# Per-tap semaphore ordering for the spatial and temporal convolutions, a staged top-k index buffer, and separated waits on ScalarE and VectorE

A Trainium2 kernel in raw Bass, reviewed for correctness before it was run.

## The reference

~~~python
import numpy as np
import jax
import jax.numpy as jnp
def _softmax(x, axis=-1):
    return jax.nn.softmax(x, axis=axis)
def _gelu(x):
    return jax.nn.gelu(x, approximate=True)
def _silu(x):
    return jax.nn.silu(x)
def _sigmoid(x):
    return jax.nn.sigmoid(x)
def _layernorm(x, axis=-1, eps=1e-5):
    m = jnp.mean(x, axis=axis, keepdims=True)
    v = jnp.var(x, axis=axis, keepdims=True)
    return (x - m) / jnp.sqrt(v + eps)
def _scatter_add(tgt, idx, src, axis=0):
    return tgt.at[idx].add(src)
def _segment_sum(src, seg, n):
    return jax.ops.segment_sum(src, seg, n)
kernel_name = 'mk_conv_seq_d1_conv_nchw16_5d5294'
def setup_inputs(seed: int = 0):
    np.random.seed(seed)
    _w = jnp.asarray
    def _rec_inputs():
        import jax
        import jax.numpy as jnp
        _gk = jax.random.key(seed)
        x = -0.0001266 + 0.9999 * jax.random.normal(jax.random.fold_in(_gk, 1), (16, 16, 197, 768), jnp.float32)
        return x
    x = _rec_inputs()
    def _L0_conv_setup():
        import math
        import jax
        import jax.numpy as jnp
        import numpy as np
        from jax import lax
        HEADS = 4
        TOPK = 8
        def _gelu(x):
            return jax.nn.gelu(x, approximate=False)
        def _ln(x, g, b, eps=1e-05):
            m = x.mean(-1, keepdims=True)
            v = ((x - m) ** 2).mean(-1, keepdims=True)
            return (x - m) * lax.rsqrt(v + eps) * g + b
        key = jax.random.key(seed)
        ks = jax.random.split(key, 16)
        B, T, N, C, A = (16, 16, 196, 768, 192)
        def w(k, shape, s=0.02):
            return jax.random.normal(k, shape, jnp.float32) * s
        return dict(x=w(ks[0], (B, T, N + 1, C), 1.0), down_w=w(ks[1], (A, C)), down_b=jnp.zeros((A,), jnp.float32), ldw_w=w(ks[2], (A, 1, 3, 3), 0.1), lpw_w=w(ks[3], (A, A), 0.05), lnorm_g=jnp.ones((A,), jnp.float32), lnorm_b=jnp.zeros((A,), jnp.float32), tdw_w=w(ks[4], (A, 1, 3), 0.1), tpw_w=w(ks[5], (A, A), 0.05), tmlp_w1=w(ks[6], (2 * A, A), 0.05), tmlp_b1=jnp.zeros((2 * A,), jnp.float32), tmlp_w2=w(ks[7], (A, 2 * A), 0.05), tmlp_b2=jnp.zeros((A,), jnp.float32), tnorm_g=jnp.ones((A,), jnp.float32), tnorm_b=jnp.zeros((A,), jnp.float32), attn_in_w=w(ks[8], (3 * A, A), 0.05), attn_in_b=jnp.zeros((3 * A,), jnp.float32), attn_out_w=w(ks[9], (A, A), 0.05), attn_out_b=jnp.zeros((A,), jnp.float32), aproj_w=w(ks[10], (A, A), 0.05), aproj_b=jnp.zeros((A,), jnp.float32), anorm_g=jnp.ones((A,), jnp.float32), anorm_b=jnp.zeros((A,), jnp.float32), gate_w1=w(ks[11], (A, 2 * A), 0.05), gate_b1=jnp.zeros((A,), jnp.float32), gate_w2=w(ks[12], (3 * A, A), 0.05), gate_b2=jnp.zeros((3 * A,), jnp.float32), up_w=w(ks[13], (C, A), 0.02), up_b=jnp.zeros((C,), jnp.float32), cls_w=w(ks[14], (C, A), 0.02), cls_b=jnp.zeros((C,), jnp.float32))
    _L0_conv_all = _L0_conv_setup()
    _L0_conv_in = {k: v for k, v in _L0_conv_all.items() if k in ('down_w', 'down_b', 'ldw_w', 'lpw_w', 'lnorm_g', 'lnorm_b', 'tdw_w', 'tpw_w', 'tmlp_w1', 'tmlp_b1', 'tmlp_w2', 'tmlp_b2', 'tnorm_g', 'tnorm_b', 'attn_in_w', 'attn_in_b', 'attn_out_w', 'attn_out_b', 'aproj_w', 'aproj_b', 'anorm_g', 'anorm_b', 'gate_w1', 'gate_b1', 'gate_w2', 'gate_b2', 'up_w', 'up_b', 'cls_w', 'cls_b', )}
    del _L0_conv_all
    return {
        "x": x,
        "L0_conv_down_w": _L0_conv_in["down_w"],
        "L0_conv_down_b": _L0_conv_in["down_b"],
        "L0_conv_ldw_w": _L0_conv_in["ldw_w"],
        "L0_conv_lpw_w": _L0_conv_in["lpw_w"],
        "L0_conv_lnorm_g": _L0_conv_in["lnorm_g"],
        "L0_conv_lnorm_b": _L0_conv_in["lnorm_b"],
        "L0_conv_tdw_w": _L0_conv_in["tdw_w"],
        "L0_conv_tpw_w": _L0_conv_in["tpw_w"],
        "L0_conv_tmlp_w1": _L0_conv_in["tmlp_w1"],
        "L0_conv_tmlp_b1": _L0_conv_in["tmlp_b1"],
        "L0_conv_tmlp_w2": _L0_conv_in["tmlp_w2"],
        "L0_conv_tmlp_b2": _L0_conv_in["tmlp_b2"],
        "L0_conv_tnorm_g": _L0_conv_in["tnorm_g"],
        "L0_conv_tnorm_b": _L0_conv_in["tnorm_b"],
        "L0_conv_attn_in_w": _L0_conv_in["attn_in_w"],
        "L0_conv_attn_in_b": _L0_conv_in["attn_in_b"],
        "L0_conv_attn_out_w": _L0_conv_in["attn_out_w"],
        "L0_conv_attn_out_b": _L0_conv_in["attn_out_b"],
        "L0_conv_aproj_w": _L0_conv_in["aproj_w"],
        "L0_conv_aproj_b": _L0_conv_in["aproj_b"],
        "L0_conv_anorm_g": _L0_conv_in["anorm_g"],
        "L0_conv_anorm_b": _L0_conv_in["anorm_b"],
        "L0_conv_gate_w1": _L0_conv_in["gate_w1"],
        "L0_conv_gate_b1": _L0_conv_in["gate_b1"],
        "L0_conv_gate_w2": _L0_conv_in["gate_w2"],
        "L0_conv_gate_b2": _L0_conv_in["gate_b2"],
        "L0_conv_up_w": _L0_conv_in["up_w"],
        "L0_conv_up_b": _L0_conv_in["up_b"],
        "L0_conv_cls_w": _L0_conv_in["cls_w"],
        "L0_conv_cls_b": _L0_conv_in["cls_b"],
    }
def reference(x, L0_conv_down_w, L0_conv_down_b, L0_conv_ldw_w, L0_conv_lpw_w, L0_conv_lnorm_g, L0_conv_lnorm_b, L0_conv_tdw_w, L0_conv_tpw_w, L0_conv_tmlp_w1, L0_conv_tmlp_b1, L0_conv_tmlp_w2, L0_conv_tmlp_b2, L0_conv_tnorm_g, L0_conv_tnorm_b, L0_conv_attn_in_w, L0_conv_attn_in_b, L0_conv_attn_out_w, L0_conv_attn_out_b, L0_conv_aproj_w, L0_conv_aproj_b, L0_conv_anorm_g, L0_conv_anorm_b, L0_conv_gate_w1, L0_conv_gate_b1, L0_conv_gate_w2, L0_conv_gate_b2, L0_conv_up_w, L0_conv_up_b, L0_conv_cls_w, L0_conv_cls_b):
    import jax
    import jax.numpy as jnp
    def _L0_conv_ref(x, down_w, down_b, ldw_w, lpw_w, lnorm_g, lnorm_b, tdw_w, tpw_w, tmlp_w1, tmlp_b1, tmlp_w2, tmlp_b2, tnorm_g, tnorm_b, attn_in_w, attn_in_b, attn_out_w, attn_out_b, aproj_w, aproj_b, anorm_g, anorm_b, gate_w1, gate_b1, gate_w2, gate_b2, up_w, up_b, cls_w, cls_b):
        import math
        import jax
        import jax.numpy as jnp
        import numpy as np
        from jax import lax
        HEADS = 4
        TOPK = 8
        def _gelu(x):
            return jax.nn.gelu(x, approximate=False)
        def _ln(x, g, b, eps=1e-05):
            m = x.mean(-1, keepdims=True)
            v = ((x - m) ** 2).mean(-1, keepdims=True)
            return (x - m) * lax.rsqrt(v + eps) * g + b
        cls_tok = x[:, :, :1, :]
        patch = x[:, :, 1:, :]
        b, t, n, _ = patch.shape
        hw = int(math.isqrt(n))
        a = down_w.shape[0]
        ph = jnp.einsum('btnc,ac->btna', patch, down_w) + down_b
        delta = jnp.concatenate([jnp.zeros_like(ph[:, :1]), ph[:, 1:] - ph[:, :-1]], axis=1)
        loc = ph.reshape(b * t, hw, hw, a).transpose(0, 3, 1, 2)
        loc = lax.conv_general_dilated(loc, ldw_w, (1, 1), 'SAME', feature_group_count=a, dimension_numbers=('NCHW', 'OIHW', 'NCHW'))
        loc = _gelu(loc)
        loc = jnp.einsum('bchw,dc->bdhw', loc, lpw_w)
        loc = loc.transpose(0, 2, 3, 1).reshape(b, t, n, a)
        local = _ln(loc, lnorm_g, lnorm_b)
        tr = delta.transpose(0, 2, 3, 1).reshape(b * n, a, t)
        tr = lax.conv_general_dilated(tr, tdw_w, (1,), 'SAME', feature_group_count=a, dimension_numbers=('NCH', 'OIH', 'NCH'))
        tr = _gelu(tr)
        tr = jnp.einsum('nct,dc->ndt', tr, tpw_w)
        tr = tr.reshape(b, n, a, t).transpose(0, 3, 1, 2)
        h1 = _gelu(jnp.einsum('btna,ha->btnh', tr, tmlp_w1) + tmlp_b1)
        tr = jnp.einsum('btnh,ah->btna', h1, tmlp_w2) + tmlp_b2
        transition = _ln(tr, tnorm_g, tnorm_b)
        kk = min(TOPK, n)
        sal = jnp.abs(delta).mean(-1)
        _, idx = lax.top_k(sal, kk)
        bi = jnp.arange(b)[:, None, None]
        ti = jnp.arange(t)[None, :, None]
        anchor = (ph + delta)[bi, ti, idx]
        tok = anchor.transpose(0, 2, 1, 3).reshape(b * kk, t, a)
        qkv = tok @ attn_in_w.T + attn_in_b
        q, k_, v = jnp.split(qkv, 3, axis=-1)
        dh = a // HEADS
        def heads(z):
            return z.reshape(b * kk, t, HEADS, dh).transpose(0, 2, 1, 3)
        q, k_, v = (heads(q), heads(k_), heads(v))
        att = jax.nn.softmax(jnp.einsum('bhqd,bhkd->bhqk', q, k_) / math.sqrt(dh), axis=-1)
        out = jnp.einsum('bhqk,bhkd->bhqd', att, v).transpose(0, 2, 1, 3).reshape(b * kk, t, a)
        out = out @ attn_out_w.T + attn_out_b
        out = out @ aproj_w.T + aproj_b
        anchor_tok = out.reshape(b, kk, t, a).transpose(0, 2, 1, 3)
        anchor_map = jnp.zeros_like(ph).at[bi, ti, idx].add(anchor_tok)
        anchor_map = _ln(anchor_map, anorm_g, anorm_b)
        dp = jnp.abs(delta).mean((1, 2))
        ap = anchor_tok.mean((1, 2))
        g = jnp.concatenate([dp, ap], axis=-1)
        g = _gelu(g @ gate_w1.T + gate_b1) @ gate_w2.T + gate_b2
        gw = jax.nn.softmax(g.reshape(b, 3, a), axis=1)[:, :, None, None, :]
        fused = gw[:, 0] * local + gw[:, 1] * transition + gw[:, 2] * anchor_map
        patch_out = patch + fused @ up_w.T + up_b
        cls_out = cls_tok + fused.mean(2, keepdims=True) @ cls_w.T + cls_b
        return jnp.concatenate([cls_out, patch_out], axis=2)
    def _gn(v, G=8, eps=1e-5):
        B_, C_, H_, W_ = v.shape
        g = v.reshape(B_, G, C_ // G, H_, W_)
        m = jnp.mean(g, axis=(2, 3, 4), keepdims=True)
        s = jnp.var(g, axis=(2, 3, 4), keepdims=True)
        return ((g - m) / jnp.sqrt(s + eps)).reshape(v.shape)
    def _ln_c(v, eps=1e-6):
        m = jnp.mean(v, axis=1, keepdims=True)
        s = jnp.var(v, axis=1, keepdims=True)
        return (v - m) / jnp.sqrt(s + eps)
    def _ln_t(v, eps=1e-5):
        m = jnp.mean(v, axis=-1, keepdims=True)
        s = jnp.var(v, axis=-1, keepdims=True)
        return (v - m) / jnp.sqrt(s + eps)
    def _to_tokens(v):
        B_, C_, H_, W_ = v.shape
        return v.reshape(B_, C_, H_ * W_).transpose(0, 2, 1)
    def _from_tokens(t, like):
        B_, C_, H_, W_ = like.shape
        return t.transpose(0, 2, 1).reshape(B_, C_, H_, W_)
    x = _L0_conv_ref(x, L0_conv_down_w, L0_conv_down_b, L0_conv_ldw_w, L0_conv_lpw_w, L0_conv_lnorm_g, L0_conv_lnorm_b, L0_conv_tdw_w, L0_conv_tpw_w, L0_conv_tmlp_w1, L0_conv_tmlp_b1, L0_conv_tmlp_w2, L0_conv_tmlp_b2, L0_conv_tnorm_g, L0_conv_tnorm_b, L0_conv_attn_in_w, L0_conv_attn_in_b, L0_conv_attn_out_w, L0_conv_attn_out_b, L0_conv_aproj_w, L0_conv_aproj_b, L0_conv_anorm_g, L0_conv_anorm_b, L0_conv_gate_w1, L0_conv_gate_b1, L0_conv_gate_w2, L0_conv_gate_b2, L0_conv_up_w, L0_conv_up_b, L0_conv_cls_w, L0_conv_cls_b)
    return x
_drawn_inputs = setup_inputs
def setup_inputs(seed=0):
    import zlib
    import numpy as np
    out = dict(_drawn_inputs(seed))
    spreads = {'L0_conv_down_b': (0.0, 0.445),
     'L0_conv_lnorm_g': (1.0, 0.6),
     'L0_conv_lnorm_b': (0.0, 0.8),
     'L0_conv_tmlp_b1': (0.0, 0.8),
     'L0_conv_tmlp_b2': (0.0, 0.795),
     'L0_conv_tnorm_g': (1.0, 0.6),
     'L0_conv_tnorm_b': (0.0, 0.8),
     'L0_conv_attn_in_b': (0.0, 0.8),
     'L0_conv_attn_out_b': (0.0, 0.8),
     'L0_conv_aproj_b': (0.0, 0.731),
     'L0_conv_anorm_g': (1.0, 0.6),
     'L0_conv_anorm_b': (0.0, 0.8),
     'L0_conv_gate_b1': (0.0, 2.0),
     'L0_conv_gate_b2': (0.0, 0.71),
     'L0_conv_up_b': (0.0, 0.1),
     'L0_conv_cls_b': (0.0, 0.8)}
    factors = {'L0_conv_tdw_w': 4.527,
     'L0_conv_tpw_w': 4.406,
     'L0_conv_tmlp_w1': 4.426,
     'L0_conv_attn_in_w': 3.529,
     'L0_conv_attn_out_w': 3.438,
     'L0_conv_aproj_w': 3.083,
     'L0_conv_gate_w1': 3.012,
     'L0_conv_cls_w': 8.0}
    for name, (base, spread) in spreads.items():
        noise = np.random.default_rng([zlib.crc32(name.encode()), seed]).standard_normal(out[name].shape)
        drawn = base * np.exp(spread * noise) if base else spread * noise
        out[name] = jnp.asarray(drawn.astype(out[name].dtype))
    for name, factor in factors.items():
        out[name] = (out[name] * factor).astype(out[name].dtype)
    return out
~~~

## The kernel before

This version failed with a data race:

~~~text
RaceCondition: Single-core race (core 0)
READ(CV) without proper synchronization with prior op WRITE(CV) which is DVE instruction #19, but this READ is only synchronized with DVE instructions through #16.
Prior Instruction I-5526 : DVE TensorScalarPtr wait:S[conv_gelu]>=0 out=[dt.float32@CV_set:[[900, 96], [15, 29], [1, 14]]] in=[dt.float32@PH_set:[[1836, 96], [15, 29], [1, 14]], dt.float32@VA_set+28:[[52, 96], [1, 1]]] op0=AluOpType.mult reverse0=False op1=AluOpType.bypass reverse1=False apply_transpose=False is_tensor_scalar_addr=False is_scalar_tensor_tensor=False is_tensor_tensor_scan=False negate_second_output=False 
Current Instruction I-5528 : DVE TensorScalarPtr out=[dt.float32@CV_set:[[900, 96], [15, 29], [1, 14]]] in=[dt.float32@PH_set+1:[[1836, 96], [15, 29], [1, 14]], dt.float32@VA_set+29:[[52, 96], [1, 1]], dt.float32@CV_set:[[900, 96], [15, 29], [1, 14]]] op0=AluOpType.mult reverse0=False op1=AluOpType.add reverse1=False apply_transpose=False is_tensor_scalar_addr=False is_scalar_tensor_tensor=True is_tensor_tensor_scan=False negate_second_output=False 
~~~

Parts that the change does not touch are left out, as marked.

~~~python
from contextlib import ExitStack
import concourse.bass as bass
from concourse import mybir
F32 = mybir.dt.float32
U32 = mybir.dt.uint32
ACT = mybir.ActivationFunctionType
ALU = mybir.AluOpType
AX = mybir.AxisListType
B, T, SIDE, C, A = 16, 16, 14, 768, 192
HW = SIDE * SIDE
PT = 2 * HW
HA = A // 2
KC = C // 128
PAIRS = T // 2
NPAIR = B * PAIRS
HID = 2 * A
KH = HID // 128
TOPK, HEADS = 8, 4
DH = A // HEADS
NANC = T * TOPK
EPS = 1e-5
PITCH = SIDE + 1
FP = PITCH * PITCH
GUARD = PITCH + 1
ROWS = 2 * SIDE + 1
SPAN = ROWS * PITCH
# ... lines 27 to 40 left out
NSETUP = 2 * A + 2 * HID
CHAIN = {
# ... lines 43 to 52 left out
def build(nc, xp, xcls, wdown, w96, wsetup, wcls, w2, aout, v96, v48, v128, consts, out, outcls):
    ds = bass.ds
    with ExitStack() as ctx:
        def sb(name, shape, dt=F32):
            return ctx.enter_context(nc.sbuf_tensor(name, shape, dt))
        def sem(name):
            return ctx.enter_context(nc.semaphore(name))
        WD = sb("WD", [128, KC, A])
        W = sb("W", [HA, NW96])
        W1P = sb("W1P", [HA, 2, HID])
        W2 = sb("W2", [128, KH, A])
        AOUT = sb("AOUT", [DH, HEADS, A])
        VA = sb("VA", [HA, NV96])
        VH = sb("VH", [DH, 3, HEADS])
        VP = sb("VP", [128, KH + 2 * KC])
        CST = sb("CST", [128, 2, 128])
        ONES = sb("ONES", [HA, 128])
        EPSC = sb("EPSC", [HA, 1])
        WM = sb("WM", [128, 8])
# ... lines 72 to 77 left out
        LPW, UP, AIN = wt("lpw", A), wt("up", C), wt("attn_in", 3 * A)
        APR, GW1, GW2 = wt("aproj", A), wt("gate1", A), wt("gate2", 3 * A)
        LDW = vec("ldw").rearrange("p (h k) -> p h k", k=9)
        TDW = vec("tdw").rearrange("p (h k) -> p h k", k=3)
        IDENT, MASK = CST[:, 0, :], CST[:, 1, :]
        XA = sb("XA", [128, KC, PT])
        XC = sb("XC", [128, KC, PT])
        PH = sb("PH", [HA, 2, GUARD + 4 * FP + 2])
        DL = sb("DL", [HA, 2, T + 2, HW])
        NRM = sb("NRM", [HA, 4, PAIRS, PT])
        CV = sb("CV", [HA, 2, 2 * FP])
        TV = sb("TV", [HA, 2, PT])
        GL = sb("GL", [HA, 2, PT])
        H1 = sb("H1", [128, KH, PT])
        AD = sb("AD", [HA, 2, PT])
        ADS = sb("ADS", [HA, PT])
        SQ = sb("SQ", [HA, 2, PT])
        SQS = sb("SQS", [HA, 2, PT])
        RY = sb("RY", [HA, 2, PT])
        RT = sb("RT", [HA, 2, PT])
        FT = sb("FT", [HA, 2, PT])
        FU = sb("FU", [HA, 2, 2, PT])
        FS = sb("FS", [HA, 2, B * T])
        MX = sb("MX", [1, 2, TOPK])
        IDX = sb("IDX", [1, 2 * PAIRS, 2 * TOPK], U32)
        DPS = sb("DPS", [HA, 2, 2, PAIRS])
        G = sb("G", [HA, 2, 4, NANC])
        TOK = sb("TOK", [HA, 2, NANC])
        QH = sb("QH", [DH, HEADS, NANC])
        KHD = sb("KHD", [DH, HEADS, NANC])
        VV = sb("VV", [NANC, A])
        S = sb("S", [NANC, HEADS, NANC])
        ST = sb("ST", [NANC, HEADS, NANC])
        SM = sb("SM", [NANC, 3, HEADS])
        OH = sb("OH", [DH, HEADS, NANC])
        A1 = sb("A1", [HA, 2, NANC])
        A2 = sb("A2", [HA, 2, NANC])
        XCN = sb("XCN", [HA, 2, NANC])
        ASQ = sb("ASQ", [HA, 2, NANC])
        AY = sb("AY", [HA, NANC])
        AT = sb("AT", [HA, NANC])
        Z = sb("Z", [HA, 2, NANC])
        GIN = sb("GIN", [HA, 4])
        GH = sb("GH", [HA, 2])
        GT = sb("GT", [HA, 6])
        GM = sb("GM", [HA, 2])
        GG = sb("GG", [HA, 6])
        GB = sb("GB", [HA, 6])
        GC = sb("GC", [HA, 2])
        PS = ctx.enter_context(nc.psum_tensor("PS", [128, 8, 512], F32))
        wts_loaded = sem("wts_loaded")
        consts_set = sem("consts_set")
        setup_pe = sem("setup_pe")
        setup_dve = sem("setup_dve")
        setup_act = sem("setup_act")
        xa_loaded = [sem(f"xa_loaded{h}") for h in range(2)]
        xc_loaded = [sem(f"xc_loaded{h}") for h in range(2)]
        stored = [sem(f"stored{h}") for h in range(2)]
        xa_used = sem("xa_used")
        ph_ready = sem("ph_ready")
        delta_ready = sem("delta_ready")
        abs_ready = sem("abs_ready")
        abs_summed = sem("abs_summed")
        sal_ready = sem("sal_ready")
        topk_step = sem("topk_step")
        gathered = sem("gathered")
        conv_ready = sem("conv_ready")
        conv_gelu = sem("conv_gelu")
        tconv_ready = sem("tconv_ready")
        tconv_gelu = sem("tconv_gelu")
        lpw_done = sem("lpw_done")
        local_out = sem("local_out")
        sq_ready = sem("sq_ready")
        sq_summed = sem("sq_summed")
        w1_done = sem("w1_done")
        h_ready = sem("h_ready")
        w2_done = sem("w2_done")
        trans_out = sem("trans_out")
        stats_done = sem("stats_done")
        rs_first = sem("rs_first")
        rs_square = sem("rs_square")
        newton_a = sem("newton_a")
        newton_b = sem("newton_b")
        newton_c = sem("newton_c")
        normed = sem("normed")
        weighted = sem("weighted")
        fused = sem("fused")
        scattered = sem("scattered")
        up_done = sem("up_done")
        resid = sem("resid")
        chain_pe = sem("chain_pe")
        chain_act = sem("chain_act")
        chain_dve = sem("chain_dve")
        cls_loaded = sem("cls_loaded")
        cls_mean = sem("cls_mean")
        cls_mm = sem("cls_mm")
        cls_out = sem("cls_out")
        cls_stored = sem("cls_stored")
        block = ctx.enter_context(nc.Block())
        WEIGHT_LOADS = 10
        HK = KC // 2
        def halves(bank, n=PT, p=HA):
            return PS[0:p, bank:bank + 2, 0:n]
        def ph_base(slot):
            return GUARD + slot * (2 * FP)
        def window(tile, half, start, frames=2):
            v = tile[:, half, ds(start, frames * FP)]
            return v.rearrange("p (f r c) -> p f r c", r=PITCH, c=PITCH)[:, :, 0:SIDE, 0:SIDE]
        def frame2(tile, start):
            v = tile[:, :, ds(start, FP)]
            return v.rearrange("p h (r c) -> p h r c", c=PITCH)[:, :, 0:SIDE, 0:SIDE]
        def rows(tile, half, start):
            v = tile[:, half, ds(start, SPAN)]
            return v.rearrange("p (r c) -> p r c", c=PITCH)[:, :, 0:SIDE]
        @block.sync
        def _(sp):
            for dst, src in ((WD[:], wdown), (W[:], w96), (XC[0:HA].rearrange("p k n -> p (k n)")[:, 0:NSETUP], wsetup),
                             (W2[:], w2), (AOUT[:], aout), (VA[:], v96), (VH[:], v48), (VP[:], v128),
                             (CST[:], consts)):
                sp.dma_start(dst, src).then_inc(wts_loaded, 16)
            def load_xa(s):
                for h in range(2):
                    sp.wait_ge(xa_used, 2 * s + (h + 1))
# ... lines 201 to 209 left out
            AHEAD = PAIRS + 2
# ... lines 211 to 230 left out
        def _(pe):
            setup = XC[0:HA].rearrange("p k n -> p (k n)")
            TPW = setup[:, 0:2 * A].rearrange("p (h c) -> p h c", h=2)
# ... lines 234 to 244 left out
            mm.then_inc(setup_pe, 1)
            pe.sem_inc(xa_used, 2)
            pe.wait_ge(setup_act, 1)
            pe.wait_ge(setup_dve, 7)
# ... lines 249 to 266 left out
            def salience(s):
                pe.wait_ge(abs_summed, s + 1)
                pe.wait_ge(newton_a, s)
                nc.tensor.matmul(PS[0:1, 7, 0:PT], ONES[:, 0:1], ADS[:], start=True, stop=True).then_inc(sal_ready, 1)
            def hidden(s, with_a):
                pe.wait_ge(tconv_gelu, s + 1)
                if with_a:
                    pe.wait_ge(ph_ready, 2 * s + 4)
                pe.wait_ge(newton_a, s + 1)
                for m in range(KH):
                    for h in range(2):
                        mm = nc.tensor.matmul(PS[:, (0, 1, 6)[m], 0:PT], W1P[:, h, 128 * m:128 * m + 128], TV[:, h, :],
                                              start=(h == 0), stop=(h == 1))
                    mm.then_inc(w1_done, 1)
            def transition(s):
                pe.wait_ge(local_out, s + 1)
                for k in range(KH):
                    pe.wait_ge(h_ready, KH * s + (KH + k + 1))
                    for m in range(2):
                        mm = nc.tensor.matmul(PS[0:HA, 2 + m, 0:PT], W2[:, k, HA * m:HA * m + HA], H1[:, k, :],
                                              start=(k == 0), stop=(k == KH - 1))
                mm.then_inc(w2_done, 1)
            def stats(s, with_a):
                for n in range(2):
                    pe.wait_ge(sq_summed, 2 * s + (n + 1))
                    if n and with_a:
                        pe.wait_ge(topk_step, 4 * s + 8)
                    mm = nc.tensor.matmul(PS[0:HA, 6 + n, 0:PT], ONES[:, 0:HA], SQS[:, n, :], start=True, stop=True)
                mm.then_inc(stats_done, 1)
            def up(k):
                pe.wait_ge(scattered, k + 1)
                for m in range(KC):
                    pe.wait_ge(resid, KC * k + (m + 1))
                    for h in range(2):
                        mm = nc.tensor.matmul(PS[:, 4 + m % 2, 0:PT], UP[:, h, 128 * m:128 * m + 128],
                                              FU[:, k & 1, h, :], start=(h == 0), stop=(h == 1))
                    mm.then_inc(up_done, 1)
            def chain(c):
                pe.wait_ge(resid, KC * PAIRS * c + 2)
                pe.wait_ge(chain_dve, after("dve", c, "tok"))
                for part in range(2):
                    for hd in range(HEADS):
                        col = part * A + hd * DH
                        for h in range(2):
                            mm = nc.tensor.matmul(PS[0:DH, 4 + part, hd * NANC:(hd + 1) * NANC],
                                                  AIN[:, h, col:col + DH], TOK[:, h, :], start=(h == 0), stop=(h == 1))
                mm.then_inc(chain_pe, 1)
                pe.wait_ge(chain_dve, after("dve", c, "q"))
                for h in range(2):
# ... lines 316 to 392 left out
                up(k)
            pe.wait_ge(cls_loaded, 32)
            pe.wait_ge(cls_mean, 1)
            WC = XC[0:HA].rearrange("p k n -> p (k n)")[:, 0:2 * C].rearrange("p (h n) -> p h n", h=2)
            for m in range(KC):
                pe.wait_ge(resid, KC * NPAIR + 2)
                if m >= 2:
                    pe.wait_ge(cls_out, m - 1)
                for h in range(2):
                    mm = nc.tensor.matmul(PS[:, 4 + m % 2, 0:B * T], WC[:, h, 128 * m:128 * m + 128], FS[:, h, :],
                                          start=(h == 0), stop=(h == 1))
                mm.then_inc(cls_mm, 1)
        @block.scalar
        def _(act):
            act.sem_inc(h_ready, KH)
            act.wait_ge(setup_pe, 2)
            act.wait_ge(consts_set, 4)
            nc.scalar.activation(W1P[:], PS[0:HA, 0:2, 0:HID], ACT.Identity).then_inc(setup_act, 1)
            act.wait_ge(setup_dve, 7)
            def take_ph(s, j):
                act.wait_ge(xa_used, 2 * s + 4)
                act.wait_ge(gathered, s)
                act.wait_ge(delta_ready, 2 * s)
                for h in range(2):
                    nc.scalar.activation(window(PH, h, ph_base(j & 1)),
                                         PS[0:HA, h, 0:PT].rearrange("p (f r c) -> p f r c", f=2, c=SIDE),
                                         ACT.Identity, bias=vec("down_b")[:, h:h + 1]).then_inc(ph_ready, 1)
            def take_abs(s, b, j):
                act.wait_ge(delta_ready, 2 * s + 2)
                act.wait_ge(abs_summed, s)
                for h in range(2):
                    nc.scalar.activation(AD[:, h, :], DL[:, h, ds(2 * j + 1, 2), :].rearrange("p f n -> p (f n)"), ACT.Abs,
                                         accum_out=DPS[:, h, b & 1, ds(j, 1)]).then_inc(abs_ready, 1)
            def take_local(s, j):
                act.wait_ge(lpw_done, s + 1)
                act.wait_ge(fused, s + 1)
                nc.scalar.activation(NRM[:, 0:2, j, :], halves(2), ACT.Identity).then_inc(local_out, 1)
                act.wait_ge(local_out, s + 1)
                act.wait_ge(sq_summed, 2 * s)
                nc.scalar.activation(SQ[:], NRM[:, 0:2, j, :], ACT.Square).then_inc(sq_ready, 1)
            def gelus(s):
                act.wait_ge(tconv_ready, s + 1)
                nc.scalar.activation(TV[:], TV[:], ACT.Gelu).then_inc(tconv_gelu, 1)
                act.wait_ge(w2_done, s)
                for m in range(KH):
                    act.wait_ge(w1_done, KH * s + (m + 1))
                    nc.scalar.activation(H1[:, m, :], PS[:, (0, 1, 6)[m], 0:PT], ACT.Gelu,
                                         bias=VP[:, m:m + 1]).then_inc(h_ready, 1)
            def take_transition(s, j):
                act.wait_ge(w2_done, s + 1)
                for h in range(2):
                    nc.scalar.activation(NRM[:, 2 + h, j, :], PS[0:HA, 2 + h, 0:PT], ACT.Identity,
                                         bias=vec("mlp_b2")[:, h:h + 1]).then_inc(trans_out, 1)
                act.wait_ge(trans_out, 2 * s + 2)
                act.wait_ge(sq_summed, 2 * s + 1)
                nc.scalar.activation(SQ[:], NRM[:, 2:4, j, :], ACT.Square).then_inc(sq_ready, 1)
            def conv_gelus(s):
                act.wait_ge(conv_ready, s + 1)
                act.wait_ge(lpw_done, s)
                for h in range(2):
                    nc.scalar.activation(GL[:, h, :].rearrange("p (f r c) -> p f r c", f=2, c=SIDE),
                                         window(CV, h, 0), ACT.Gelu).then_inc(conv_gelu, 1)
            def rsqrts(s):
                act.wait_ge(stats_done, s + 1)
                act.wait_ge(normed, s)
                nc.scalar.activation(RY[:], halves(6), ACT.Abs_reciprocal_sqrt, bias=EPSC[:]).then_inc(rs_first, 1)
                act.wait_ge(rs_first, s + 1)
                nc.scalar.activation(RT[:], RY[:], ACT.Square).then_inc(rs_square, 1)
            def chain(c):
                act.wait_ge(chain_pe, after("pe", c, "v"))
                nc.scalar.activation(VV[:], PS[:, 4, 0:A], ACT.Identity).then_inc(chain_act, 1)
                act.wait_ge(chain_dve, after("dve", c, "shifted"))
                nc.scalar.activation(S[:], S[:], ACT.Exp).then_inc(chain_act, 1)
                act.wait_ge(chain_dve, after("dve", c, "centred"))
                nc.scalar.activation(ASQ[:], XCN[:], ACT.Square).then_inc(chain_act, 1)
                act.wait_ge(chain_dve, after("dve", c, "gate1"))
                nc.scalar.activation(GH[:], GH[:], ACT.Gelu).then_inc(chain_act, 1)
                act.wait_ge(chain_dve, after("dve", c, "gshift"))
                nc.scalar.activation(GT[:], GT[:], ACT.Exp).then_inc(chain_act, 1)
                act.wait_ge(chain_pe, after("pe", c, "var"))
# ... lines 473 to 500 left out
                    back(s - 1, j - 1)
                    conv_gelus(s)
                    rsqrts(s - 1)
            back(NPAIR - 1, PAIRS - 1)
            chain(B - 1)
            rsqrts(NPAIR - 1)
        @block.gpsimd
        def _(pool):
            pool.memset(PH[:], 0.0).then_inc(consts_set, 1)
            pool.memset(DL[:, :, 0, :], 0.0).then_inc(consts_set, 1)
            pool.memset(DL[:, :, T + 1, :], 0.0).then_inc(consts_set, 1)
            pool.sem_inc(gathered, 1)
            pool.wait_ge(consts_set, 4)
            def sum_abs(s):
                pool.wait_ge(abs_ready, 2 * s + 2)
                pool.wait_ge(sal_ready, s)
                nc.gpsimd.tensor_tensor(ADS[:], AD[:, 0, :], AD[:, 1, :], ALU.add).then_inc(abs_summed, 1)
            def sum_squares(s, n):
                pool.wait_ge(sq_ready, 2 * s + (n + 1))
                pool.wait_ge(stats_done, s)
                nc.gpsimd.tensor_tensor(SQS[:, n, :], SQ[:, 0, :], SQ[:, 1, :], ALU.add).then_inc(sq_summed, 1)
            def gather(s, b, j):
                pool.wait_ge(topk_step, 4 * s + 4)
                for f in range(2):
                    for r in range(TOPK):
                        token = pool.value_load(IDX[0:1, s & (2 * PAIRS - 1), f * TOPK + r:f * TOPK + r + 1],
                                                min_val=0, max_val=HW - 1)
                        row = (token * 4682) >> 16
                        col = (2 * j + f) * TOPK + r
                        nc.gpsimd.tensor_copy(G[:, b & 1, 0:2, ds(col, 1)],
                                              PH[:, :, ds(token + row + ((j & 1) * (2 * FP) + (GUARD + f * FP)), 1)])
                        last = nc.gpsimd.tensor_copy(G[:, b & 1, 2:4, ds(col, 1)],
                                                     DL[:].rearrange("p h f n -> p h (f n)")[:, :, ds(token + (2 * j + (f + 1)) * HW, 1)])
                last.then_inc(gathered, 1)
            def scatter(k, j):
                pool.wait_ge(fused, k + (PAIRS + 1))
                for f in range(2):
                    for r in range(TOPK):
                        token = pool.value_load(IDX[0:1, k & (2 * PAIRS - 1), f * TOPK + r:f * TOPK + r + 1],
                                                min_val=0, max_val=HW - 1)
                        at = FU[:, k & 1, :, ds(token + f * HW, 1)]
                        last = nc.gpsimd.tensor_tensor(at, at, Z[:, :, ds((2 * j + f) * TOPK + r, 1)], ALU.add)
                last.then_inc(scattered, 1)
            sum_abs(0)
            gather(0, 0, 0)
            with pool.Fori(1, PAIRS) as j:
                sum_abs(j)
                sum_squares(j - 1, 0)
                gather(j, 0, j)
                sum_squares(j - 1, 1)
            with pool.Fori(1, B) as b:
                s = b * PAIRS
                sum_abs(s)
# ... lines 554 to 556 left out
                scatter(s - PAIRS, 0)
                with pool.Fori(1, PAIRS) as j:
                    s = b * PAIRS + j
                    sum_abs(s)
# ... lines 561 to 565 left out
            sum_squares(NPAIR - 1, 1)
            with pool.Fori(0, PAIRS) as j:
                scatter(NPAIR - PAIRS + j, j)
        @block.vector
        def _(dve):
            v = nc.vector
            dve.sem_inc(newton_a, 1)
            dve.sem_inc(fused, PAIRS)
            dve.sem_inc(resid, 2)
            dve.sem_inc(up_done, KC)
            v.memset(EPSC[:], EPS)
            v.memset(ONES[:], 1.0 / A).then_inc(consts_set, 1)
            dve.wait_ge(consts_set, 4)
            dve.wait_ge(wts_loaded, 16 * (WEIGHT_LOADS - 1))
            v.tensor_reduce(WM[0:HA, 0:2], LPW, AX.X, ALU.add)
            v.tensor_reduce(WM[:, 2:2 + KH], W2[:], AX.X, ALU.add).then_inc(setup_dve, 1)
            dve.wait_ge(setup_dve, 1)
            v.tensor_scalar(WM[:, 2:2 + KH], WM[:, 2:2 + KH], 1.0 / A, None, ALU.mult).then_inc(setup_dve, 1)
            v.tensor_scalar(WM[0:HA, 0:2], WM[0:HA, 0:2], 1.0 / A, None, ALU.mult).then_inc(setup_dve, 1)
            dve.wait_ge(setup_dve, 3)
            for h in range(2):
                v.tensor_scalar(LPW[:, h, :], LPW[:, h, :], WM[0:HA, h:h + 1], None, ALU.subtract)
            for k in range(KH):
                v.tensor_scalar(W2[:, k, :], W2[:, k, :], WM[:, 2 + k:3 + k], None, ALU.subtract).then_inc(setup_dve, 1)
            dve.wait_ge(setup_pe, 3)
            v.tensor_tensor(vec("mlp_b2"), vec("mlp_b2"), PS[0:HA, 2, 0:1].to_broadcast([HA, 2]), ALU.subtract).then_inc(setup_dve, 1)
            def delta(s, b, j):
                dve.wait_ge(ph_ready, 2 * s + 2)
                here = ph_base(j & 1)
                before = here if isinstance(j, int) and j == 0 else ph_base(1 - (j & 1)) + FP
                for f, prev in ((0, before), (1, here)):
                    v.tensor_tensor(DL[:, :, ds(2 * j + 1 + f, 1), :].rearrange("p h f (r c) -> p h (f r) c", c=SIDE),
                                    frame2(PH, here + f * FP), frame2(PH, prev), ALU.subtract).then_inc(delta_ready, 1)
            def tconv(s, j, with_a=True):
                dve.wait_ge(w1_done, KH * s)
                dve.wait_ge(delta_ready, 2 * s + (4 if with_a else 2))
                for k in range(3):
                    for h in range(2):
                        src = DL[:, h, ds(2 * j + k, 2), :].rearrange("p f n -> p (f n)")
                        if k == 0:
                            v.tensor_scalar(TV[:, h, :], src, TDW[:, h, 0:1], None, ALU.mult)
                        else:
                            last = v.scalar_tensor_tensor(out=TV[:, h, :], in0=src, scalar=TDW[:, h, k:k + 1],
                                                          in1=TV[:, h, :], op0=ALU.mult, op1=ALU.add)
                last.then_inc(tconv_ready, 1)
            def conv_tap(s, j, k):
                off = (k // 3 - 1) * PITCH + (k % 3 - 1)
                for h in range(2):
                    src, dst = rows(PH, h, ph_base(j & 1) + off), rows(CV, h, 0)
                    if k == 0:
                        if h == 0:
                            dve.wait_ge(conv_gelu, 2 * s)
                        last = v.tensor_scalar(dst, src, LDW[:, h, 0:1], None, ALU.mult)
                    else:
                        last = v.scalar_tensor_tensor(out=dst, in0=src, scalar=LDW[:, h, k:k + 1], in1=dst,
                                                      op0=ALU.mult, op1=ALU.add)
                if k == 8:
                    last.then_inc(conv_ready, 1)
            def frame_sums(k):
                dve.wait_ge(scattered, k + 1)
                v.tensor_reduce(FS[:, :, ds(2 * k, 2)], FU[:, k & 1, :, :].rearrange("p h (f n) -> p h f n", f=2), AX.X, ALU.add)
            def residual(k, m):
                dve.wait_ge(up_done, KC * k + (m + 1 + KC))
                if m % HK == 0:
                    dve.wait_ge(xc_loaded[m // HK], 16 * k + 16)
                v.scalar_tensor_tensor(out=XC[:, m, :], in0=PS[:, 4 + m % 2, 0:PT], scalar=VP[:, KH + m:KH + m + 1],
                                       in1=XC[:, m, :], op0=ALU.add, op1=ALU.add).then_inc(resid, 1)
            def topk(s):
                dve.wait_ge(sal_ready, s + 1)
                for f in range(2):
                    sal = PS[0:1, 7, f * HW:(f + 1) * HW]
                    v.max(MX[:, f, :], sal).then_inc(topk_step, 1)
                for f in range(2):
                    sal = PS[0:1, 7, f * HW:(f + 1) * HW]
                    dve.wait_ge(topk_step, 4 * s + 2)
                    v.max_index(IDX[0:1, s & (2 * PAIRS - 1), f * TOPK:(f + 1) * TOPK], MX[:, f, :], sal).then_inc(topk_step, 1)
            def fuse(k, j):
                dve.wait_ge(up_done, KC * k)
                for h in range(2):
                    v.tensor_scalar(FT[:, h, :], NRM[:, 2 + h, j, :], GG[:, 2 + h:3 + h], GC[:, h:h + 1],
                                    ALU.mult, ALU.add).then_inc(weighted, 1)
                for h in range(2):
                    dve.wait_ge(weighted, 2 * k + (h + 1))
                    last = v.scalar_tensor_tensor(out=FU[:, k & 1, h, :], in0=NRM[:, h, j, :], scalar=GG[:, h:h + 1],
                                                  in1=FT[:, h, :], op0=ALU.mult, op1=ALU.add)
                last.then_inc(fused, 1)
            def finalize(s, j):
                dve.wait_ge(rs_square, s + 1)
                v.scalar_tensor_tensor(out=RT[:], in0=halves(6), scalar=EPSC[:], in1=RT[:],
                                       op0=ALU.add, op1=ALU.mult).then_inc(newton_a, 1)
                dve.wait_ge(newton_a, s + 2)
                v.tensor_scalar(RT[:], RT[:], -0.5, 1.5, ALU.mult, ALU.add).then_inc(newton_b, 1)
                dve.wait_ge(newton_b, s + 1)
                v.tensor_tensor(RY[:], RY[:], RT[:], ALU.mult).then_inc(newton_c, 1)
                dve.wait_ge(newton_c, s + 1)
                for n in range(2):
                    last = v.tensor_tensor(NRM[:, 2 * n:2 * n + 2, j, :], NRM[:, 2 * n:2 * n + 2, j, :],
                                           RY[:, n:n + 1, :].to_broadcast([HA, 2, PT]), ALU.mult)
                last.then_inc(normed, 1)
            def chain(c):
                def done(instruction, step):
                    instruction.then_inc(chain_dve, 1)
                    dve.wait_ge(chain_dve, after("dve", c, step))
                done(v.tensor_reduce(GIN[:, 0:2], DPS[:, :, c & 1, :], AX.X, ALU.add), "dp")
                done(v.tensor_scalar(GIN[:, 0:2], GIN[:, 0:2], 1.0 / (T * HW), None, ALU.mult), "dp_scaled")
                dve.wait_ge(gathered, PAIRS * c + (PAIRS + 1))
                done(v.tensor_tensor(TOK[:], G[:, c & 1, 0:2, :], G[:, c & 1, 2:4, :], ALU.add), "tok")
                dve.wait_ge(chain_pe, after("pe", c, "qk"))
                for part, dst, step in ((0, QH, "q"), (1, KHD, "k")):
                    done(v.tensor_tensor(dst[:], PS[0:DH, 4 + part, 0:HEADS * NANC].rearrange("p (h n) -> p h n", h=HEADS),
                                         VH[:, part, :].unsqueeze(2).to_broadcast([DH, HEADS, NANC]), ALU.add), step)
                dve.wait_ge(chain_pe, after("pe", c, "scores"))
                done(v.scalar_tensor_tensor(out=S[:], in0=PS[:, 5, 0:HEADS * NANC].rearrange("p (h n) -> p h n", h=HEADS),
                                            scalar=float(DH) ** -0.5,
                                            in1=MASK.unsqueeze(1).to_broadcast([NANC, HEADS, NANC]),
                                            op0=ALU.mult, op1=ALU.add), "masked")
                done(v.tensor_reduce(SM[:, 0, :], S[:], AX.X, ALU.max), "max")
                done(v.tensor_tensor(S[:], S[:], SM[:, 0, :].unsqueeze(2).to_broadcast([NANC, HEADS, NANC]),
                                     ALU.subtract), "shifted")
                dve.wait_ge(chain_act, after("act", c, "exp"))
                done(v.tensor_reduce(SM[:, 1, :], S[:], AX.X, ALU.add), "sum")
                done(v.reciprocal(SM[:, 2, :], SM[:, 1, :]), "recip")
                done(v.tensor_tensor(S[:], S[:], SM[:, 2, :].unsqueeze(2).to_broadcast([NANC, HEADS, NANC]),
                                     ALU.mult), "prob")
                dve.wait_ge(chain_pe, after("pe", c, "turned"))
                done(v.tensor_copy(ST[:], PS[:, 4, 0:HEADS * NANC].rearrange("p (h n) -> p h n", h=HEADS)), "turned")
                dve.wait_ge(chain_pe, after("pe", c, "mixed"))
                done(v.tensor_tensor(OH[:], PS[0:DH, 5, 0:HEADS * NANC].rearrange("p (h n) -> p h n", h=HEADS),
                                     VH[:, 2, :].unsqueeze(2).to_broadcast([DH, HEADS, NANC]), ALU.add), "mixed")
                for bank, dst, bias, step in ((4, A1, "out_b", "out"), (5, A2, "proj_b", "anchor")):
                    dve.wait_ge(chain_pe, after("pe", c, step))
                    done(v.tensor_tensor(dst[:], PS[0:HA, bank, 0:2 * NANC].rearrange("p (h n) -> p h n", h=2),
                                         vec(bias).unsqueeze(2).to_broadcast([HA, 2, NANC]), ALU.add), step)
                done(v.tensor_reduce(GIN[:, 2:4], A2[:], AX.X, ALU.add), "ap")
                done(v.tensor_scalar(GIN[:, 2:4], GIN[:, 2:4], 1.0 / NANC, None, ALU.mult), "ap_scaled")
                dve.wait_ge(chain_pe, after("pe", c, "mean_gate1"))
                done(v.tensor_tensor(XCN[:], A2[:], PS[0:HA, 4, 0:NANC].unsqueeze(1).to_broadcast([HA, 2, NANC]),
                                     ALU.subtract), "centred")
                done(v.tensor_tensor(GH[:], vec("gate_b1"), PS[0:HA, 4, 256:258], ALU.add), "gate1")
                dve.wait_ge(chain_pe, after("pe", c, "gate2"))
                done(v.tensor_tensor(GT[:], vec("gate_b2"), PS[0:HA, 4, 300:306], ALU.add), "gate2")
                done(v.tensor_tensor(GM[:], GT[:, 0:2], GT[:, 2:4], ALU.max), "gmax1")
                done(v.tensor_tensor(GM[:], GM[:], GT[:, 4:6], ALU.max), "gmax2")
# ... lines 709 to 711 left out
                dve.wait_ge(chain_act, after("act", c, "gate_exp"))
                done(v.tensor_tensor(GM[:], GT[:, 0:2], GT[:, 2:4], ALU.add), "gsum1")
                done(v.tensor_tensor(GM[:], GM[:], GT[:, 4:6], ALU.add), "gsum2")
                done(v.reciprocal(GM[:], GM[:]), "grecip")
                done(v.tensor_tensor(g3, g3, GM[:].unsqueeze(1).to_broadcast(three), ALU.mult), "gates")
                done(v.tensor_tensor(GG[:], GT[:], vec("gain"), ALU.mult), "gains")
                done(v.tensor_tensor(GB[:], GT[:], vec("beta"), ALU.mult), "betas")
                done(v.tensor_tensor(GC[:], GB[:, 0:2], GB[:, 2:4], ALU.add), "const1")
                done(v.tensor_tensor(GC[:], GC[:], GB[:, 4:6], ALU.add), "const2")
                dve.wait_ge(chain_act, after("act", c, "rsqrt_sq"))
                done(v.scalar_tensor_tensor(out=AT[:], in0=PS[0:HA, 5, 0:NANC], scalar=EPSC[:], in1=AT[:],
                                            op0=ALU.add, op1=ALU.mult), "newton1")
                done(v.tensor_scalar(AT[:], AT[:], -0.5, 1.5, ALU.mult, ALU.add), "newton2")
                done(v.tensor_tensor(AY[:], AY[:], AT[:], ALU.mult), "newton3")
                dve.wait_ge(scattered, PAIRS * c)
                done(v.tensor_tensor(Z[:], XCN[:], AY[:].unsqueeze(1).to_broadcast([HA, 2, NANC]), ALU.mult), "znorm")
                done(v.tensor_tensor(Z[:], Z[:], GG[:, 4:6].unsqueeze(2).to_broadcast([HA, 2, NANC]), ALU.mult), "z")
            def finish_and_conv(k, s, j):
                frame_sums(k)
                for m in range(KC):
                    residual(k, m)
                    if s is not None:
                        conv_tap(s, j, m)
                if s is not None:
                    for m in range(KC, 9):
                        conv_tap(s, j, m)
# ... lines 738 to 748 left out
            with dve.Fori(1, B) as b:
# ... lines 750 to 758 left out
                with dve.Fori(1, PAIRS) as j:
# ... lines 760 to 765 left out
                    finalize(s - 1, j - 1)
                finish_and_conv(b * PAIRS - 1, None, None)
            tconv(NPAIR - 1, PAIRS - 1, False)
            chain(B - 1)
            fuse(NPAIR - PAIRS, 0)
            finalize(NPAIR - 1, PAIRS - 1)
            with dve.Fori(1, PAIRS) as j:
                fuse(NPAIR - PAIRS + j, j)
                finish_and_conv(NPAIR - PAIRS - 1 + j, None, None)
            finish_and_conv(NPAIR - 1, None, None)
            v.tensor_scalar(FS[:], FS[:], 1.0 / HW, None, ALU.mult).then_inc(cls_mean, 1)
            XK = XA[:].rearrange("p k n -> p (k n)")[:, 0:KC * B * T].rearrange("p (k n) -> p k n", k=KC)
            dve.wait_ge(cls_loaded, 32)
            for m in range(KC):
                dve.wait_ge(cls_mm, m + 1)
                v.scalar_tensor_tensor(out=XK[:, m, :], in0=PS[:, 4 + m % 2, 0:B * T],
                                       scalar=VP[:, KH + KC + m:KH + KC + m + 1], in1=XK[:, m, :],
                                       op0=ALU.add, op1=ALU.add).then_inc(cls_out, 1)
def kernel(**inputs):
    import numpy as np
# ... lines 786 to 801 left out
    place = np.arange(NANC)
    mask = np.where((place[:, None] - place[None, :]) % TOPK == 0, 0.0, -1e30)
    arrays = {
        "xp": x[:, :, 1:, :].reshape(B, PAIRS, 2, HW, KC, 128).transpose(0, 1, 5, 4, 2, 3).reshape(NPAIR, 128, KC, PT),
# ... lines 806 to 819 left out
    args = [nc.dram_tensor(k, v.shape, F32, kind="ExternalInput").ap() for k, v in arrays.items()]
    args.append(nc.dram_tensor("out", (NPAIR, 128, KC, PT), F32, kind="ExternalOutput").ap())
    args.append(nc.dram_tensor("outcls", (128, KC * B * T), F32, kind="ExternalOutput").ap())
# ... lines 823 to 828 left out
~~~

## The change

The change makes every multiply-accumulate tap of the two depthwise convolutions wait for the earlier tap that wrote the same half of `CV` or `TV`, using `conv_taps` and `tconv_taps` in place of one completion increment per pair. The two halves stay interleaved, so a tap waits for the tap two places back and not for the one just issued. Top-k indices now land in a fixed tile `IDN` and are copied into the rotating `IDX` slot, which makes five `topk_step` increments per pair. `hold` puts certain waits on a separate semaphore instruction, so that the instruction after it carries no wait.

~~~diff
--- before.py
+++ after.py
@@ -98,8 +98,9 @@
         FT = sb("FT", [HA, 2, PT])
         FU = sb("FU", [HA, 2, 2, PT])
         FS = sb("FS", [HA, 2, B * T])
         MX = sb("MX", [1, 2, TOPK])
+        IDN = sb("IDN", [1, 2 * TOPK], U32)
         IDX = sb("IDX", [1, 2 * PAIRS, 2 * TOPK], U32)
         DPS = sb("DPS", [HA, 2, 2, PAIRS])
         G = sb("G", [HA, 2, 4, NANC])
         TOK = sb("TOK", [HA, 2, NANC])
@@ -126,8 +127,9 @@
         GC = sb("GC", [HA, 2])
         PS = ctx.enter_context(nc.psum_tensor("PS", [128, 8, 512], F32))
         wts_loaded = sem("wts_loaded")
         consts_set = sem("consts_set")
+        holds = sem("holds")
         setup_pe = sem("setup_pe")
         setup_dve = sem("setup_dve")
         setup_act = sem("setup_act")
         xa_loaded = [sem(f"xa_loaded{h}") for h in range(2)]
@@ -140,11 +142,11 @@
         abs_summed = sem("abs_summed")
         sal_ready = sem("sal_ready")
         topk_step = sem("topk_step")
         gathered = sem("gathered")
-        conv_ready = sem("conv_ready")
+        conv_taps = sem("conv_taps")
         conv_gelu = sem("conv_gelu")
-        tconv_ready = sem("tconv_ready")
+        tconv_taps = sem("tconv_taps")
         tconv_gelu = sem("tconv_gelu")
         lpw_done = sem("lpw_done")
         local_out = sem("local_out")
         sq_ready = sem("sq_ready")
@@ -174,8 +176,11 @@
         cls_out = sem("cls_out")
         cls_stored = sem("cls_stored")
         block = ctx.enter_context(nc.Block())
         WEIGHT_LOADS = 10
+        def hold(eng, semaphore, value):
+            eng.wait_ge(semaphore, value)
+            eng.sem_inc(holds, 1)
         HK = KC // 2
         def halves(bank, n=PT, p=HA):
             return PS[0:p, bank:bank + 2, 0:n]
         def ph_base(slot):
@@ -289,9 +294,9 @@
             def stats(s, with_a):
                 for n in range(2):
                     pe.wait_ge(sq_summed, 2 * s + (n + 1))
                     if n and with_a:
-                        pe.wait_ge(topk_step, 4 * s + 8)
+                        pe.wait_ge(topk_step, 5 * s + 10)
                     mm = nc.tensor.matmul(PS[0:HA, 6 + n, 0:PT], ONES[:, 0:HA], SQS[:, n, :], start=True, stop=True)
                 mm.then_inc(stats_done, 1)
             def up(k):
                 pe.wait_ge(scattered, k + 1)
@@ -411,44 +416,44 @@
             act.wait_ge(setup_dve, 7)
             def take_ph(s, j):
                 act.wait_ge(xa_used, 2 * s + 4)
                 act.wait_ge(gathered, s)
-                act.wait_ge(delta_ready, 2 * s)
+                hold(act, delta_ready, 2 * s)
                 for h in range(2):
                     nc.scalar.activation(window(PH, h, ph_base(j & 1)),
                                          PS[0:HA, h, 0:PT].rearrange("p (f r c) -> p f r c", f=2, c=SIDE),
                                          ACT.Identity, bias=vec("down_b")[:, h:h + 1]).then_inc(ph_ready, 1)
             def take_abs(s, b, j):
                 act.wait_ge(delta_ready, 2 * s + 2)
-                act.wait_ge(abs_summed, s)
+                hold(act, abs_summed, s)
                 for h in range(2):
                     nc.scalar.activation(AD[:, h, :], DL[:, h, ds(2 * j + 1, 2), :].rearrange("p f n -> p (f n)"), ACT.Abs,
                                          accum_out=DPS[:, h, b & 1, ds(j, 1)]).then_inc(abs_ready, 1)
             def take_local(s, j):
                 act.wait_ge(lpw_done, s + 1)
-                act.wait_ge(fused, s + 1)
+                hold(act, fused, s + 1)
                 nc.scalar.activation(NRM[:, 0:2, j, :], halves(2), ACT.Identity).then_inc(local_out, 1)
                 act.wait_ge(local_out, s + 1)
-                act.wait_ge(sq_summed, 2 * s)
+                hold(act, sq_summed, 2 * s)
                 nc.scalar.activation(SQ[:], NRM[:, 0:2, j, :], ACT.Square).then_inc(sq_ready, 1)
             def gelus(s):
-                act.wait_ge(tconv_ready, s + 1)
+                act.wait_ge(tconv_taps, 6 * s + 6)
                 nc.scalar.activation(TV[:], TV[:], ACT.Gelu).then_inc(tconv_gelu, 1)
                 act.wait_ge(w2_done, s)
                 for m in range(KH):
                     act.wait_ge(w1_done, KH * s + (m + 1))
                     nc.scalar.activation(H1[:, m, :], PS[:, (0, 1, 6)[m], 0:PT], ACT.Gelu,
                                          bias=VP[:, m:m + 1]).then_inc(h_ready, 1)
             def take_transition(s, j):
-                act.wait_ge(w2_done, s + 1)
+                hold(act, w2_done, s + 1)
                 for h in range(2):
                     nc.scalar.activation(NRM[:, 2 + h, j, :], PS[0:HA, 2 + h, 0:PT], ACT.Identity,
                                          bias=vec("mlp_b2")[:, h:h + 1]).then_inc(trans_out, 1)
                 act.wait_ge(trans_out, 2 * s + 2)
-                act.wait_ge(sq_summed, 2 * s + 1)
+                hold(act, sq_summed, 2 * s + 1)
                 nc.scalar.activation(SQ[:], NRM[:, 2:4, j, :], ACT.Square).then_inc(sq_ready, 1)
             def conv_gelus(s):
-                act.wait_ge(conv_ready, s + 1)
+                act.wait_ge(conv_taps, 18 * s + 18)
                 act.wait_ge(lpw_done, s)
                 for h in range(2):
                     nc.scalar.activation(GL[:, h, :].rearrange("p (f r c) -> p f r c", f=2, c=SIDE),
                                          window(CV, h, 0), ACT.Gelu).then_inc(conv_gelu, 1)
@@ -519,9 +524,9 @@
                 pool.wait_ge(sq_ready, 2 * s + (n + 1))
                 pool.wait_ge(stats_done, s)
                 nc.gpsimd.tensor_tensor(SQS[:, n, :], SQ[:, 0, :], SQ[:, 1, :], ALU.add).then_inc(sq_summed, 1)
             def gather(s, b, j):
-                pool.wait_ge(topk_step, 4 * s + 4)
+                pool.wait_ge(topk_step, 5 * s + 5)
                 for f in range(2):
                     for r in range(TOPK):
                         token = pool.value_load(IDX[0:1, s & (2 * PAIRS - 1), f * TOPK + r:f * TOPK + r + 1],
                                                 min_val=0, max_val=HW - 1)
@@ -602,26 +607,27 @@
                 for k in range(3):
                     for h in range(2):
                         src = DL[:, h, ds(2 * j + k, 2), :].rearrange("p f n -> p (f n)")
                         if k == 0:
-                            v.tensor_scalar(TV[:, h, :], src, TDW[:, h, 0:1], None, ALU.mult)
+                            tap = v.tensor_scalar(TV[:, h, :], src, TDW[:, h, 0:1], None, ALU.mult)
                         else:
-                            last = v.scalar_tensor_tensor(out=TV[:, h, :], in0=src, scalar=TDW[:, h, k:k + 1],
-                                                          in1=TV[:, h, :], op0=ALU.mult, op1=ALU.add)
-                last.then_inc(tconv_ready, 1)
+                            dve.wait_ge(tconv_taps, 6 * s + (2 * k + h - 1))
+                            tap = v.scalar_tensor_tensor(out=TV[:, h, :], in0=src, scalar=TDW[:, h, k:k + 1],
+                                                         in1=TV[:, h, :], op0=ALU.mult, op1=ALU.add)
+                        tap.then_inc(tconv_taps, 1)
             def conv_tap(s, j, k):
                 off = (k // 3 - 1) * PITCH + (k % 3 - 1)
                 for h in range(2):
                     src, dst = rows(PH, h, ph_base(j & 1) + off), rows(CV, h, 0)
                     if k == 0:
                         if h == 0:
                             dve.wait_ge(conv_gelu, 2 * s)
-                        last = v.tensor_scalar(dst, src, LDW[:, h, 0:1], None, ALU.mult)
+                        tap = v.tensor_scalar(dst, src, LDW[:, h, 0:1], None, ALU.mult)
                     else:
-                        last = v.scalar_tensor_tensor(out=dst, in0=src, scalar=LDW[:, h, k:k + 1], in1=dst,
-                                                      op0=ALU.mult, op1=ALU.add)
-                if k == 8:
-                    last.then_inc(conv_ready, 1)
+                        dve.wait_ge(conv_taps, 18 * s + (2 * k + h - 1))
+                        tap = v.scalar_tensor_tensor(out=dst, in0=src, scalar=LDW[:, h, k:k + 1], in1=dst,
+                                                     op0=ALU.mult, op1=ALU.add)
+                    tap.then_inc(conv_taps, 1)
             def frame_sums(k):
                 dve.wait_ge(scattered, k + 1)
                 v.tensor_reduce(FS[:, :, ds(2 * k, 2)], FU[:, k & 1, :, :].rearrange("p h (f n) -> p h f n", f=2), AX.X, ALU.add)
             def residual(k, m):
@@ -630,16 +636,18 @@
                     dve.wait_ge(xc_loaded[m // HK], 16 * k + 16)
                 v.scalar_tensor_tensor(out=XC[:, m, :], in0=PS[:, 4 + m % 2, 0:PT], scalar=VP[:, KH + m:KH + m + 1],
                                        in1=XC[:, m, :], op0=ALU.add, op1=ALU.add).then_inc(resid, 1)
             def topk(s):
-                dve.wait_ge(sal_ready, s + 1)
+                hold(dve, sal_ready, s + 1)
                 for f in range(2):
                     sal = PS[0:1, 7, f * HW:(f + 1) * HW]
                     v.max(MX[:, f, :], sal).then_inc(topk_step, 1)
                 for f in range(2):
                     sal = PS[0:1, 7, f * HW:(f + 1) * HW]
-                    dve.wait_ge(topk_step, 4 * s + 2)
-                    v.max_index(IDX[0:1, s & (2 * PAIRS - 1), f * TOPK:(f + 1) * TOPK], MX[:, f, :], sal).then_inc(topk_step, 1)
+                    hold(dve, topk_step, 5 * s + 2)
+                    v.max_index(IDN[:, f * TOPK:(f + 1) * TOPK], MX[:, f, :], sal).then_inc(topk_step, 1)
+                dve.wait_ge(topk_step, 5 * s + 4)
+                v.tensor_copy(IDX[0:1, s & (2 * PAIRS - 1), :], IDN[:]).then_inc(topk_step, 1)
             def fuse(k, j):
                 dve.wait_ge(up_done, KC * k)
                 for h in range(2):
                     v.tensor_scalar(FT[:, h, :], NRM[:, 2 + h, j, :], GG[:, 2 + h:3 + h], GC[:, h:h + 1],
~~~

## The check

The check is the build for the chip, then a run in the instruction-level simulator with its race detector on. The run must end, and the outputs must be finite and agree with the reference within bounds. The ways it can end:

A. it passes
B. a data race: two accesses to the same memory (SBUF, PSUM or DRAM) that nothing orders, a PSUM bank conflict among them
C. a semaphore race: a wait that different increments can meet, or an increment or clear that is not ordered with a wait and can change what the wait sees
D. deadlock or hang: instructions wait on each other for ever, whether the build finds the cycle, the simulator stops, or the run times out
E. NaN or inf turns up in an output or on the way
F. wrong values: finite, but they differ from the reference by more than the check allows
G. a read of memory that was never written or still holds another tile's data, or an access out of bounds
H. the build refuses the kernel: no space, an operand or instruction that the hardware rules do not allow, or a check of the builder such as low-precision accumulation
I. the chip stops the program with an error

## The review, before the run

**Spatial taps.** The reported race was tap k=1 reading `CV` written by tap k=0 on the same engine. The Trainium skill ("VectorE: DVE Perf Modes") says the pipeline drain does not make a same-engine read-after-write safe, so each tap needs a wait.
- Each pair gives 9 × 2 = 18 increments.
- Tap (k,h) needs (k-1,h), which is increment 2(k-1)+h+1 = 2k+h-1. The code waits for `18 * s + (2 * k + h - 1)`: 1 for (1,0), 2 for (1,1), 16 for (8,1).
- ScalarE waits for `18 * s + 18`, the full set. The next pair's first write waits for `conv_gelu` at 2s.

**Temporal taps.** There are six increments per pair. Taps (1,0), (1,1), (2,0) and (2,1) wait for 6s+1 to 6s+4, each the right predecessor. `gelus` waits for 6s+6. Reuse of `TV` is held by `w1_done` at KH·s, and `DL` is covered by the `delta_ready` wait.

**Top-k.** The five increments are two `max`, two `max_index` and one copy.
- `max_index` waits for 5s+2, the copy for 5s+4 and `gather` for 5s+5.
- `stats` waits for 5s+10, which is 5(s+1)+5, so bank 7 is not overwritten before pair s+1 has been read.
- Reuse of `MX` and `IDN` is ordered through the copy, `gather(s)`, `sum_abs(s+1)`, `salience(s+1)` and `sal_ready`.
- An `IDX` slot returns after 16 pairs. By then `frame_sums` on VectorE has waited for the `scattered` count of its last reader.

**`holds`.** ScalarE and VectorE both increment it, but no shown code waits on it, so no wait can be met by the wrong increment. It ends near 128 × (6+3) = 1152. `conv_taps` ends at 2304, against 2048 for `xc_loaded`. The original conditions still precede the protected instructions.

**Other VectorE dependencies.**
- `finalize` waits for `newton_a`, `newton_b` and `newton_c` between dependent steps. `fuse` waits for `weighted`, and the attention chain waits after every `done`.
- `fuse(k)` reads `NRM` long after `finalize(k)`, with cross-engine waits between.
- The final scaling of `FS` has no direct wait on the last `frame_sums`. However, residual (127,5) waits for up (127,5), whose `resid` wait of 768 covers residual (127,3). That residual follows `frame_sums(127)`.

**ScalarE and Pool.** `take_local`, `take_transition` and `rsqrts` wait on their own producers before reading back. `AD`, `SQ`, `H1` and `RY` have reuse waits. `take_ph(s)` needs gathers through s-2 and deltas through s-1.

**Shapes and initial values.** `PH` taps run from offset 0 to at most 917 of 918, and the padding is set by memset. `CV` is written over 29 rows, and the activation reads only rows 0–13 and 15–28. `IDN` adds 64 bytes per partition. Its U32 copy carries values below 196.

**Build.** A dynamic operand together with a register-valued wait on `scalar_tensor_tensor` already occurs in `fuse`. The dynamic `tensor_copy` into `IDX` that carries a wait is the one new form.

**Place of least trust.** For the first frame of each sequence, delta is exactly zero, so all 196 salience values tie. The reference picks tokens 0 to 7. The kernel relies on `max_index` giving distinct positions for eight equal values. If all eight came back as 0, `scatter` would update one `FU` element eight times with no wait between the Pool instructions, giving a race or wrong sums. Nothing shown settles that behaviour, but the change does not alter it. The omitted loop bodies also leave some deadlock risk, since the earlier run stopped during the first pair's convolution.

The visible counts and the reuse of each buffer close, so passing is the likeliest outcome, though the later loops are unproven.

A 54%, B 17%, C 3%, D 7%, E 2%, F 9%, G 2%, H 5%, I 1%.

Forecast: A

## The result

The version passed the check.

## Why

The failure before the change was a same-engine read-after-write. The tool printed a READ(CV) by the second instruction, which scales by `VA_set+29`, after a WRITE(CV) by the first, which scales by `VA_set+28`. These are taps k=1 and k=0 of the same half. The Trainium skill page "VectorE: DVE Perf Modes" says that the drain between VectorE instructions does not make such a read safe. Its stale reads were measured between consecutive instructions, and one intervening VectorE instruction removed them; here the other half's tap stood between, so what the old code would have read on a chip is not shown. The earlier run stopped there; the printed wait is for `conv_gelu` to reach 0, which is 2s for s=0. It says nothing about later code; the new run does.

**Spatial taps.** `dve.wait_ge(conv_taps, 18 * s + (2 * k + h - 1))` asks for the increment of tap (k-1, h). Within a pair, tap (1,0) waits for 1, (1,1) for 2 and (8,1) for 16. Only VectorE increments the semaphore, in issue order, so no other increment can meet the wait. One less in the formula would let (1,0) start with nothing completed, which is the old race. `act.wait_ge(conv_taps, 18 * s + 18)` holds the GELU for all 18.

**Temporal taps.** The pattern is the same with six increments: waits of 6s+1 to 6s+4, and 6s+6 in `gelus`. The k=0 write is held by `dve.wait_ge(w1_done, KH * s)`.

**Top-k count.** Each pair now makes five increments, so every reader moves from a stride of 4 to 5.
- In `gather`, the old 4s+4 at s=0 would be met after the second `max_index` but before the copy, so `IDX` could be read too early.
- In `stats`, the old 4s+8 at s=0 would be met by pair 0's five and three of pair 1's. If `gather` kept its old count too, the second `max_index` of pair 1 could then still be reading bank 7 while PE writes it.
- The diff uses `5 * s + 5` and `5 * s + 10`. Both count the copy.

**`IDN` and `MX`.** The copy waits for `5 * s + 4`, both `max_index` results. That wait on VectorE also means that both reads of `MX` are over before the next pair's `max`. The next pair's `max_index` waits for 5(s+1)+2 = 5s+7, which cannot be reached without the copy's increment, so `IDN` is free.

**`hold`.** The condition still stands before the protected instruction in the same engine's stream. `holds` is incremented by two engines, but no shown line waits on it.

**`FS` scaling.** The last in-place scaling has no wait of its own. It is covered because residual (127,5) needs `up`, whose `resid` wait of 768, less the initial 2, covers residual (127,3), issued after `frame_sums(127)`.

What the evidence does not settle: the pass shows that the whole run ended with no race and with values in bounds, but not which line each fact depends on. In the first frame of each sequence delta is exactly zero, so all salience values tie. What `max_index` returned is not printed. The separate contribution of `hold` is also open: a version with the tap waits and without `hold` was not run. The slips named above were not run either.

## On a chip

The skill page on ScalarE says that its tables are piecewise cubics with function-dependent error, and nothing shown measures Gelu or `Abs_reciprocal_sqrt` on a chip. The choice that `max_index` makes among eight equal values on silicon rests on nothing shown.

## The review in hindsight

The forecast was right. The deciding step was counting the new increments against every wait: the predecessor formula "2k+h-1", the full sets of 18 and 6, and the stride of five carried through `gather` and `stats`. The indirect argument for the last `FS` scaling was also needed and holds.

One comparison was weaker than it looked. "`conv_taps` ends at 2304, against 2048 for `xc_loaded`" sets the new count beside one that the earlier run shown had not reached, since it stopped in the first pair. The passing run, not the comparison, shows that the count is accepted in the simulator.

The reuse of `MX` and `IDN` was closed by a chain through `gather`, `sum_abs`, `salience` and `sal_ready`. The waits for 5s+4 and 5s+7 in `topk` itself close it in two lines.

The place of least trust, tied salience in the first frame, was a fair doubt, and it was correctly noted that the change leaves it as it was. The pass shows that it did not break the check, though not which indices came out.

## What to carry to other kernels

When several instructions on VectorE accumulate into one buffer, each after the first needs a wait or an explicit drain that covers the one before it on the same data: the race detector asked for such an order above, and the skill page on VectorE says that the pipeline drain after every instruction is no substitute. With interleaved halves, write the count for tap (k,h) and test the first and last taps with numbers. When the number of increments per trip changes, find every wait on that semaphore on every engine and recompute the stride as well as the offset.
